# A change to a kernel

A Trainium2 kernel in raw Bass. Each change is traced through the code before it is run; then its result is given, and at the end why.

## The inputs

From the reference program:

~~~python
kernel_name = 'mk_seq_postln_d2_jaxref_r8_4c3368'
~~~

The reference program's inputs, by name, type and shape:

~~~text
L0_attn_x: float32 [4, 1024, 128]
L0_attn_w_qkv: float32 [8, 16, 48]
L0_attn_w_proj: float32 [8, 16, 16]
L0_attn_b_proj: float32 [128]
L0_ffn_W_router: float32 [128, 8]
L0_ffn_b_router: float32 [8]
L0_ffn_W1: float32 [8, 128, 512]
L0_ffn_b1: float32 [8, 512]
L0_ffn_W2: float32 [8, 512, 128]
L0_ffn_b2: float32 [8, 128]
L1_attn_a: float32 [128]
L1_attn_b: float32 [128]
L1_attn_out_w: float32 [128, 128]
L1_attn_out_b: float32 [128]
L1_attn_n1_w: float32 [128]
L1_attn_n2_w: float32 [128]
L1_attn_w1_w: float32 [512, 128]
L1_attn_w1_b: float32 [512]
L1_attn_w2_w: float32 [512, 128]
L1_attn_w2_b: float32 [512]
L1_attn_w3_w: float32 [128, 512]
L1_attn_w3_b: float32 [128]
L1_ffn_wqkv: float32 [2, 128, 1536]
L1_ffn_q_scale: float32 [2, 64]
L1_ffn_k_scale: float32 [2, 64]
L1_ffn_wo: float32 [2, 512, 128]
L1_ffn_ln_g: float32 [2, 128]
L1_ffn_ln_b: float32 [2, 128]
L1_ffn_w1: float32 [2, 128, 682]
L1_ffn_b1: float32 [2, 682]
L1_ffn_w2: float32 [2, 341, 128]
L1_ffn_b2: float32 [2, 128]
~~~

## The kernel

This version passes the check below. Parts that the changes do not touch are left out, as marked.

~~~python
from contextlib import ExitStack
import numpy as np
import concourse.bass as bass
from concourse import mybir
ALU = mybir.AluOpType
ACT = mybir.ActivationFunctionType
AX = mybir.AxisListType
F32 = mybir.dt.float32
BF16 = mybir.dt.bfloat16
U32 = mybir.dt.uint32
P = 128
B, N, C = 4, 1024, 128
T = B * N
NT = T // P
NS = T // 512
TB = N // P
H0, D0, G0 = 16, 8, 8
HG = 4
# ... lines 19 to 27 left out
L2, H2, DH, WINDOW = 2, 8, 64, 64
INNER = H2 * DH
PAIRS = H2 // 2
# ... lines 31 to 34 left out
LNS = 2 * NS
EPS = 1e-5
class Chain:
    def __init__(self, eng, sem, settled):
        self.settled = settled
        self.eng, self.sem, self.base, self.n, self.done = eng, sem, 0, 0, 0
    def loop(self, turn, per):
        self.done += self.n
        self.base, self.n, self.per = self.done + turn * per, 0, per
    def close(self, turns):
        assert self.n == self.per, (self.n, self.per)
        self.done += turns * self.per
        self.base, self.n = self.done, 0
    def link(self, ins, settle=False):
        self.n += 1
        ins.then_inc(self.sem, 1)
        self.eng.wait_ge(self.sem, self.base + self.n)
        if settle:
            self.settle()
    def settle(self):
        self.eng.nop().then_inc(self.settled, 1)
# ... lines 56 to 65 left out
def network_kernel(nc, d, out):
    ctx = ExitStack()
    with ctx:
# ... lines 69 to 74 left out
        PS = ctx.enter_context(nc.psum_tensor("PS", [P, 8, 512], F32))
        parts_dram = nc.dram_tensor("parts_dram", [2, 3, B * P, N], BF16, kind="Internal").ap()
        max_dram = nc.dram_tensor("max_dram", [NBUF, 3, HG * N], BF16, kind="Internal").ap()
        x_tm = sb("x_tm", [P, NT, C])
# ... lines 79 to 161 left out
        x5 = sb("x5", [P, NT, C], at=lo)
# ... lines 163 to 175 left out
        yl = sb("yl", [P, 2, 4, C], at=lo)
        xl = sb("xl", [P, 2, 4, C], at=lo)
        st6l = sb("st6l", [P, 2, 4, 6], at=lo)
        mvl = sb("mvl", [P, 2, 4, 2], at=lo)
        rsl = sb("rsl", [P, 2, 4], at=lo)
# ... lines 181 to 216 left out
        (cm_ready, experts_loaded, out_stored) = \
            sems("cm_ready experts_loaded out_stored")
        (dve_chain, pool_chain, dve_settled, pool_settled) = \
# ... lines 220 to 229 left out
        (late_loaded, yl_ready, var3_ready, rstd3_ready, xl_ready, xlT_done, h_ready, kept) = \
            sems("late_loaded yl_ready var3_ready rstd3_ready xl_ready xlT_done h_ready kept")
# ... lines 232 to 242 left out
        xcm_loaded = [sem(f"xcm_loaded{b}") for b in range(B)]
        parts_stored = [[sem(f"parts_stored{b}_{w}") for w in "qk"] for b in range(B)]
# ... lines 245 to 255 left out
        def split_parts(eng, b, w, rest, done, n):
            src, to = qk32[:, b % 2, w, :], parts[:, b % 2, w, :, :]
# ... lines 258 to 260 left out
            eng.tensor_copy(to[:, 0, :], src).then_inc(done, 1)
            eng.wait_ge(done, n + 1)
            eng.tensor_tensor(rest, src, to[:, 0, :], ALU.subtract).then_inc(done, 1)
            eng.wait_ge(done, n + 2)
            eng.tensor_copy(to[:, 1, :], rest).then_inc(done, 1)
            eng.wait_ge(done, n + 3)
            eng.tensor_tensor(to[:, 2, :], rest, to[:, 1, :], ALU.subtract).then_inc(done, 1)
# ... lines 268 to 287 left out
        def norm_stats(dve, ch, src, st, mvx, h, ready, square=None):
            for t in range(4):
                ins = dve.bn_stats(st[:, h, t, :], src[:, t, :])
            ch.link(ins, settle=True)
            for t in range(4):
                ins = dve.bn_aggr(mvx[:, h, t, :], st[:, h, t, :])
            if square is not None:
                ch.link(ins)
                ch.link(dve.tensor_tensor(square[:, h, :], mvx[:, h, :, 0], mvx[:, h, :, 0], ALU.mult))
                ins = dve.tensor_tensor(mvx[:, h, :, 1], mvx[:, h, :, 1], square[:, h, :], ALU.add)
            ins.then_inc(ready, 1)
        def rstds(pool, ch, pairs, base, ready, done, mvx, r):
            def pair(i):
                ch.loop(i, 2)
                for h in range(2):
                    pool.wait_ge(ready, base + i * 2 + h + 1)
# ... lines 304 to 319 left out
        def expert_tiles(eng, tile, ch=None, per=0):
# ... lines 321 to 324 left out
            with eng.Fori(0, B - 2) as it:
                if ch is not None:
                    ch.loop(it, per)
                both(it + 1, it, False)
            if ch is not None:
                ch.close(B - 2)
            both(B - 1, B - 2, True)
        def wide_tiles(eng, tile, ch=None, per=0):
            def both(b, last):
                tile(b, 0, (b, 1))
                tile(b, 1, None if last else (b + 1, 0))
            with eng.Fori(0, B - 1) as b:
                if ch is not None:
                    ch.loop(b, 2 * per)
                both(b, False)
            if ch is not None:
                ch.close(B - 1)
            both(B - 1, True)
        NORMED = 3
        def tile_steps(eng, step, ch=None, per=0):
            for i in range(4):
                step(i, i, True, i >= 1, i >= 2)
            with eng.Fori(0, NT // 4 - 2) as it:
                if ch is not None:
                    ch.loop(it, 4 * per)
                for r in range(4):
                    step(it * 4 + (4 + r), r, True, True, True)
            if ch is not None:
                ch.close(NT // 4 - 2)
            for i in range(NT - 4, NT + 2):
                step(i, i % 4, i < NT, i <= NT, True)
        def settle(eng):
            eng.nop().then_inc(act_settled, 1)
# ... lines 358 to 362 left out
        def _(sp):
            for b in range(B):
                sp.dma_start(xcm[:, b * N:(b + 1) * N], d["x_cm"][:, b * N:(b + 1) * N]).then_inc(xcm_loaded[b], 16)
                if b == 0:
                    sp.wait_ge(blocks_zeroed, 2)
                    for g in range(G0):
                        sp.dma_start(wq_bd[g * CG:(g + 1) * CG, 3 * g * CG:3 * (g + 1) * CG], d["w_qkv"][g])\
                          .then_inc(wq_loaded, 16)
            for w in range(2):
                sp.wait_ge(split, 4 * w + 4)
                store_parts(sp, 0, w)
            for one in parts_stored[0]:
                sp.wait_ge(one, 16)
            sp.wait_ge(rows_filled, 3)
            def load_stack(g, u):
                for i in range(3):
                    for j in range(3):
                        r = (3 * i + j) * D0
                        for dst, w, part in ((qst, 0, i), (kst, 1, j)):
                            src = parts_dram[w, part, bass.ds(g * (HG * D0), HG * D0), :]\
                                .rearrange("(h d) t -> d h t", d=D0)
                            sp.dma_start(dst[r:r + D0, u, :, :], src).then_inc(stack_loaded[u], 16)
            def turn_max(it, u, used):
                sp.wait_ge(ring_used, used)
                sp.dma_start(max_dram[u].rearrange("s (r t) -> (s r) t", t=P), mT[:]).then_inc(max_stored, 16)
                sp.wait_ge(max_stored, 16 * (it * NBUF + u) + 16)
                sp.dma_start(qst[ZROWS:SROWS, u, :, :], max_dram[u].rearrange("s (h t) -> s h t", h=HG))\
# ... lines 390 to 392 left out
            for g in range(G0):
                sp.dma_start(wp_bd[g * CG:(g + 1) * CG, g * CG:(g + 1) * CG], d["w_proj"][g])\
                  .then_inc(weights_loaded, 16)
            for dst, src in ((bp_row[:], d["b_proj"].partition_broadcast(P)), (wr[:], d["w_router"]),
# ... lines 397 to 399 left out
                sp.dma_start(dst, src).then_inc(weights_loaded, 16)
            sp.dma_start(x_tm[:], d["x_tm"]).then_inc(x_loaded, 16)
            turn_max(0, 0, 65)
            for stored in parts_stored[1:]:
                for one in stored:
                    sp.wait_ge(one, 16)
            def body(it, u, used, phase, nxt, aft):
                if aft:
                    it2, u2 = later(it, u, 2)
                    sp.wait_ge(st_ready, (it * NBUF + u) * (2 * HG * TB) + 1)
# ... lines 410 to 413 left out
            attention_bodies(sp, body)
            sp.wait_ge(out_norm, 2 * NG + 1)
            for e in range(NE):
                sp.dma_start(w1s[:, e, :], d["moe_w1"][:, e, :]).then_inc(experts_loaded, 16)
                sp.dma_start(w2s[:, e, :, :], d["moe_w2"][:, e, :, :]).then_inc(experts_loaded, 16)
            for dst, src in ((ow[:], d["out_w"]), (ob_row[:], d["out_b"].partition_broadcast(P)),
                             (w3b_row[:], d["w3_b"].partition_broadcast(P)), (wu[:], d["w1_w"]), (wg[:], d["w2_w"]),
                             (w3[:], d["w3_w"]), (gu_b[:], d["gu_b"])):
                sp.dma_start(dst, src).then_inc(mid_loaded, 16)
            sp.wait_ge(z_added, NS + 1)
            for dst, src in ((wl[:], d["wqkv"]), (wo[:], d["wo"]), (ff1[:], d["ff1"]), (ff2[:], d["ff2"]), (ffb1[:], d["ffb1"]),
# ... lines 425 to 433 stand in the diff
            pool.memset(wq_bd[:], 0.0).then_inc(blocks_zeroed, 1)
            pool.memset(wp_bd[:], 0.0).then_inc(blocks_zeroed, 1)
            for t in (ident, identb):
                ch.link(pool.memset(t[:], 0.0))
                pool.affine_select(out=t[:], in_=t[:], compare_op=ALU.not_equal, fill=1.0, base=0,
                                   pattern=[[-1, P]], channel_multiplier=1).then_inc(const_ready, 1)
            pool.memset(neghalf[:], -0.5).then_inc(const_ready, 1)
            for t, base in ((onward, 1), (carry, 1 - P)):
                ch.link(pool.memset(t[:], 0.0))
                pool.affine_select(out=t[:], in_=t[:], compare_op=ALU.not_equal, fill=1.0, base=base,
# ... lines 444 to 453 left out
            for b in range(1, B):
                for w in range(2):
                    split_parts(pool, b, w, res[:, 1, :], split_late, 8 * (b - 1) + 4 * w)
            def rstd_of(ready, done, count, mvx, r, h):
                pool.wait_ge(ready, count)
                ch.settle()
                ch.link(pool.tensor_scalar(r[:, h, :], mvx[:, h, :, 1], EPS, None, ALU.add))
# ... lines 461 to 465 left out
            def beside_experts(b, h, after, before):
                if before is not None and h == 0:
                    ssm_rstds(before, (0, 1))
                if after is not None:
                    rstd_of(var_ready, rstd_ready, after[0] * 2 + after[1] + 1, mv, rstd, after[1])
                if before is not None and h == 0:
# ... lines 472 to 474 left out
            ssm_rstds(B - 1, (0, 1, 2))
            rstds(pool, ch, B, 0, var3_ready, rstd3_ready, mvl, rsl)
# ... lines 477 to 479 left out
            for l in range(L2):
                def step(i, r, proj, scores, output):
                    n, u = l * NT + i, r % 2
                    if proj:
                        pool.wait_ge(qpart_ready, n + 1)
                        wait(pool, qT_done, n)
                        pool.tensor_tensor(qkr[:, 0, :], prod[:, 0, 0, :], prod[:, 0, 1, :], ALU.add).then_inc(q_rot, 1)
                        pool.wait_ge(kpart_ready, n + 1)
                        ch.link(pool.tensor_tensor(ksum[:], prod[:, 1, 0, :], prod[:, 1, 1, :], ALU.add))
                        pool.wait_ge(ssq_ready, 2 * n + 1)
                        ch.settle()
# ... lines 491 to 494 left out
                        pool.tensor_tensor(qkr[:, 1, :].rearrange("p (h c) -> p h c", h=H2),
                                           ksum[:].rearrange("p (h c) -> p h c", h=H2),
                                           rqk[:, u, 1, :].unsqueeze(2).broadcast_to([P, H2, DH]), ALU.mult)\
                            .then_inc(k_rot, 1)
                        pool.wait_ge(ssq_ready, 2 * n + 2)
                        ch.settle()
                        ch.link(pool.tensor_scalar(rin[:, 0, :], ssq[:, u, 0, :], 1e-24, 1.0 / QK_SCALE ** 2,
                                                   ALU.max, ALU.mult))
# ... lines 503 to 506 left out
                rstds(pool, ch, B, (l + 1) * NS, var3_ready, rstd3_ready, mvl, rsl)
            rstds(pool, ch, B, (L2 + 1) * NS, var3_ready, rstd3_ready, mvl, rsl)
        @block.scalar
        def _(act):
            for credit in (o_evac, h_ready):
                act.nop().then_inc(credit, 1)
            def qk_out(b):
# ... lines 514 to 517 left out
                act.activation(qk32[:, p2, 0, :], PS[:, 0:2, :].rearrange("p a b -> p (a b)"), ACT.Copy,
                               scale=float(D0) ** -0.5).then_inc(q_evac, 1)
                act.wait_ge(k_done, b + 1)
                act.activation(qk32[:, p2, 1, :], PS[:, 2:4, :].rearrange("p a b -> p (a b)"), ACT.Copy)\
                   .then_inc(k_evac, 1)
            def v_out(b):
                act.wait_ge(v_done, b + 1)
                for t in range(2):
                    act.activation(
                        v_all[:, b * HG:(b + 1) * HG, 4 * t:4 * t + 4, :].rearrange("p g t c -> p t g c"),
                        PS[:, 4 + t, :].rearrange("p (t g c) -> p t g c", t=4, g=HG), ACT.Copy)\
                       .then_inc(v_evac, 1)
            for b in range(B - 1):
                qk_out(b)
                v_out(b)
            v_out(B - 1)
            for b in range(1, B):
# ... lines 535 to 537 left out
                if b == 1:
                    qk_out(B - 1)
# ... lines 540 to 552 left out
            def body(it, u, used, phase, nxt, aft):
# ... lines 554 to 560 left out
                for t in range(2):
                    act.activation(osb[:, 512 * t:512 * t + 512], PS[:, VALUES + t, :], ACT.Copy)\
                       .then_inc(o_evac, 1)
            attention_bodies(act, body)
            def prepare(k, b, h):
                n = b * 2 + h
                if k == 0:
                    act.wait_ge(oT_done, n + 1)
                    act.activation(ocm[:, h, :], PS[:, TURNS, :], ACT.Copy).then_inc(ocm_ready, 1)
                if k == 2:
                    act.wait_ge(x1T_done, n + 1)
                    act.activation(xc[:, h, :], PS[:, TURNS, :], ACT.Copy).then_inc(xc_ready, 1)
                    act.activation(x_cm[:, bass.ds(b * N + h * 512, 512)], PS[:, TURNS, :], ACT.Copy)\
# ... lines 574 to 577 left out
                if k == 4:
                    act.wait_ge(wT_done, n + 1)
                    act.activation(wT[:, h, :], PS[0:NE, TURNS, :], ACT.Copy).then_inc(wT_ready, 1)
# ... lines 581 to 585 left out
            def ssm_input(b):
                act.wait_ge(moe_added, (b + 1) * (2 * NE) + 2)
                for h in range(2):
                    act.wait_ge(z_ready, b * 2 + 1)
                    settle(act)
                    act.activation(yin[:, h, :, :], x_tm[:, bass.ds(b * TB + h * 4, 4), :], ACT.Copy)\
                       .then_inc(yin_ready, 1)
            def experts(b, h, after, before):
                for e in range(NE):
# ... lines 595 to 600 left out
                    if e == 0 and h == 0 and before is not None:
                        ssm_input(before)
                    if after is not None and e - 1 in STEP_AFTER:
                        prepare(STEP_AFTER[e - 1], *after)
                if after is not None:
                    prepare(STEP_AFTER[NE - 1], *after)
            expert_tiles(act, experts)
            ssm_input(B - 1)
            with act.Fori(0, NS) as i:
                for t in range(H1):
                    act.wait_ge(g_done, i * H1 + t + 1)
                    act.wait_ge(gate_done, i * H1 + t + 1)
                    act.activation(sg[:, t % 2, :], PS[:, t % 2, :], ACT.Silu, bias=gu_b[:, 1, t:t + 1])\
                       .then_inc(silu_done, 1)
            act.wait_ge(z_added, NS + 1)
            def to_shifted(b, h, base):
                act.wait_ge(xlT_done, base + b * 2 + h + 1 + 1)
                settle(act)
                act.activation(h_all[0:64, b, h * 512:h * 512 + 512], PS[0:64, 4 * h, :], ACT.Copy)
# ... lines 620 to 630 stand in the diff
            def keep_tile(i, u):
                at = (i % TB) * P
                act.activation(hs[:, u, :], h_all[:, i // TB, bass.ds(at, P)], ACT.Copy).then_inc(hs_ready, 1)
            for l in range(L2):
                act.wait_ge(h_ready, (l + 1) * NS + 1)
                def step(i, r, proj, scores, output):
                    n, u = l * NT + i, r % 2
                    if scores:
                        act.wait_ge(qT_done, n)
                        wait(act, sc_done, 2 * (n - 1))
                        for k in range(2):
                            rows = slice(64 * k, 64 * k + 64)
                            ins = act.activation(qz[rows, :, k, :],
                                                 PS[rows, 5, :].rearrange("p (c t) -> p c t", c=PAIRS), ACT.Copy)
                        ins.then_inc(qz_ready, 1)
                    if proj:
# ... lines 647 to 652 left out
                        act.activation(vring[:, r, :], PS[:, 2, :], ACT.Copy).then_inc(v_kept, 1)
                        if not (isinstance(i, int) and i == NT - 1):
                            keep_tile(i + 1, 1 - u)
                    if output:
                        for c in (0, 2):
                            act.wait_ge(pT_done, 4 * (n - 2) + c + 1)
                            wait(act, pv_done, 4 * (n - 2) + c - 1)
                            act.activation(pT[:, 0, :, :, :].rearrange("p a b c -> p (a b c)"), PS[:, 5, :], ACT.Copy)\
                               .then_inc(pTa_ready, 1)
                    for c in range(2):
# ... lines 663 to 672 left out
                        if output and c == 0:
                            act.wait_ge(pv_done, 4 * (n - 2) + 4)
                            wait(act, wo_done, n - 2)
                            act.activation(oT[:].rearrange("p c t -> p (c t)"), PS[:, 7, :], ACT.Copy)\
# ... lines 677 to 679 left out
                with act.Fori(0, NS) as i:
                    for t in range(HF):
                        k = l * NS * HF + i * HF + t
# ... lines 683 to 686 left out
                act.wait_ge(ff_added, (l + 1) * NS + 1)
                fb = (l + 1) * NS
                if l + 1 < L2:
                    with act.Fori(0, B) as b:
                        for h in range(2):
                            act.wait_ge(xlT_done, fb + b * 2 + 1)
                            settle(act)
                            act.activation(yl[:, h, :, :], x_tm[:, bass.ds(b * TB + h * 4, 4), :], ACT.Copy)\
                               .then_inc(yl_ready, 1)
# ... lines 696 to 698 left out
        def _(pe):
            for credit in (av_done, xlT_done, ff_done):
# ... lines 701 to 703 left out
            for b in range(B):
# ... lines 705 to 719 left out
            pe.wait_ge(v_evac, 2 * B)
            ring = {"base": 0, "phase": 0, "n": 0}
            def ring_slot():
                if not (isinstance(ring["base"], int) and ring["base"] + ring["n"] < 3):
                    pe.wait_ge(ring_used, ring["base"] + ring["n"] - 2)
# ... lines 725 to 772 left out
            pe.wait_ge(q_evac, B)
            pe.wait_ge(k_evac, B)
# ... lines 775 to 853 left out
            def experts(b, h, after, before):
                i = b * 2 + h
                def between(slot):
                    n = None if after is None else after[0] * 2 + after[1]
                    if before is not None and slot == 2:
                        pe.wait_ge(acc_ready, i + 1)
                        if n is not None:
                            pe.wait_ge(var_ready, n + 1)
                        ssm(0 if h == 0 else 2, before)
                    if before is not None and slot == 5 and h == 0:
# ... lines 864 to 866 left out
                    if after is not None and slot in STEP_AFTER:
                        if before is not None and slot == 3:
# ... lines 869 to 872 left out
                        if before is not None and slot == 6 and h == 0:
                            pe.wait_ge(var2_ready, before * 6 + 6)
                        prepare(STEP_AFTER[slot], *after)
                def up(e):
                    for t in range(HE):
                        pe.wait_ge(relu_done, (i * NE + e) * HE + t + 1)
                        pe.matmul(PS[:, t, :], w1s[:, e, t * P:(t + 1) * P], x_cm[:, bass.ds(i * 512, 512)],
# ... lines 880 to 897 left out
            for k in range(3):
                ssm(k, B - 1)
            pe.wait_ge(xn_ready, NS)
            pe.wait_ge(z_ready, NS + 1)
            pe.nop().then_inc(mlp_done, 1)
            with pe.Fori(0, NS) as i:
                for t in range(H1):
                    pe.wait_ge(gate_done, i * H1 + t + 1)
                    for w, done, bank in ((wg, g_done, 0), (wu, u_done, 2)):
                        pe.matmul(PS[:, bank + t % 2, :], w[:, t * P:(t + 1) * P], x_n[:, bass.ds(i * 512, 512)],
                                  start=True, stop=True).then_inc(done, 1)
                pe.wait_ge(gate_done, i * H1 + H1 + 2)
                wait(pe, z_added, i + 1)
                for t in range(4):
                    for k in range(H1):
                        mm = pe.matmul(PS[:, 4, t * P:(t + 1) * P], hm[:, k, t * P:(t + 1) * P], w3[:, k, :],
# ... lines 914 to 926 stand in the diff
                    n, u = l * NT + i, r % 2
                    j, m, w = n - 1, n - 2, 1 - u
                    if scores:
                        pe.wait_ge(q_rot, j + 1)
                        wait(pe, pTa_ready, 2 * m)
                        turn4(pe, 5, lambda c: qkr[:, 0, c * P:(c + 1) * P], qT_done)
                        pe.wait_ge(k_rot, j + 1)
                        wait(pe, pTd_ready, 2 * m)
                        turn4(pe, 6, lambda c: qkr[:, 1, c * P:(c + 1) * P], kT_done)
                    if proj:
                        pe.wait_ge(hs_ready, n + 1)
# ... lines 938 to 944 left out
                    def half_scores(c):
# ... lines 946 to 948 left out
                        for h in range(4 * c, 4 * c + 4):
                            to = PS[:, 3 + h % 4 // 2, (h % 2) * 192:(h % 2) * 192 + 192]
                            pe.matmul(to, identb[:], mask[:, (i - 1) % TB, :], start=True, stop=False)
                            mm = pe.matmul(to, qz[:, h // 2, h % 2, :], kwin[:, w, h // 2, 64:256],
# ... lines 953 to 1002 left out
                def shifted(b, h):
                    n, tile0 = l * NS + b * 2 + h, b * TB + h * 4
                    wait(pe, n_ready, n)
                    at_x = bass.ds(tile0, 4)
                    pe.matmul(four(NORMED)[:, :, 0:64], ident[:], x_tm[:, at_x, 0:64], start=True, stop=True)
                    pe.matmul(four(NORMED)[:, :, 64:P], onward[:], x_tm[:, at_x, 64:P], start=True, stop=False)
                    first = 1 - h
                    pe.matmul(four(NORMED)[:, first:4, 64:P], carry[:], x_tm[:, bass.ds(tile0 - h, 4 - first), 64:P],
                              start=False, stop=True).then_inc(moved_done, 1)
                def turned(b, h):
                    pe.wait_ge(xl_ready, (l + 1) * NS + b * 2 + h + 1)
                    turn4(pe, NORMED, lambda t: xl[:, h, t, :], xrT_done)
                def forward(b, h, after):
                    i = b * 2 + h
                    pe.wait_ge(n_ready, l * NS + i + 1)
                    if after is not None:
                        shifted(*after)
                    for t in range(HF):
                        k = l * NS * HF + i * HF + t
                        pe.wait_ge(fgate_done, k + 1)
                        for g, done, bank in ((1, fg_done, t), (0, fa_done, 5 + t)):
                            pe.matmul(PS[:, bank, :], ff1[:, l, g, t * P:(t + 1) * P], n_all[:, bass.ds(i * 512, 512)],
                                      start=True, stop=True).then_inc(done, 1)
                    if after is not None:
                        turned(*after)
                    pe.wait_ge(fgate_done, l * NS * HF + i * HF + 2 * HF)
                    wait(pe, ff_added, l * NS + i + 1)
                    for t in range(4):
                        for k in range(HF):
                            mm = pe.matmul(PS[:, 4, t * P:(t + 1) * P], hf[:, k, t * P:(t + 1) * P], ff2[:, l, k, :],
                                           start=(k == 0), stop=(k == HF - 1))
                    mm.then_inc(ff_done, 1)
                shifted(0, 0)
# ... lines 1036 to 1042 stand in the diff
            for credit in (out_norm, z_ready, z_added, ff_added):
                dve.nop().then_inc(credit, 1)
            ch = Chain(dve, dve_chain, dve_settled)
            for w in range(2):
                split_parts(dve, 0, w, res[:, 0, :], split, 4 * w)
            def fill_v(g, u):
                src = v_all[:, g, :, :].rearrange("p t (h c) -> p t h c", h=HG)
                dve.tensor_scalar(vaug[:, u, :, :, 0:D0], src, 1.0, None, ALU.mult).then_inc(vaug_ready, 1)
            dve.wait_ge(vaug_filled, 1)
            dve.wait_ge(v_evac, 2)
            fill_v(0, 0)
# ... lines 1054 to 1058 left out
            def split_max(it, u, used):
# ... lines 1060 to 1062 left out
                dve.tensor_scalar(mneg[:, 1, :], mneg[:, 0, :], -1.0, None, ALU.mult).then_inc(maxsplit, 1)
# ... lines 1064 to 1066 left out
                dve.tensor_tensor(mneg[:, 2, :], mneg[:, 1, :], mparts[:, 0, :], ALU.subtract).then_inc(maxsplit, 1)
# ... lines 1068 to 1070 left out
                dve.tensor_tensor(mparts[:, 2, :], mneg[:, 2, :], mparts[:, 1, :], ALU.subtract).then_inc(maxsplit, 1)
# ... lines 1072 to 1082 left out
            dve.wait_ge(v_evac, 2 * B)
            def body(it, u, used, phase, nxt, aft):
# ... lines 1085 to 1089 left out
                for n, (what, i) in enumerate(ring_uses(nxt, aft, True)):
                    bank = ring_bank(phase + n)
                    if what in ("next", "after"):
# ... lines 1093 to 1097 left out
                    elif what == "out":
# ... lines 1099 to 1101 left out
                        dve.tensor_tensor(o_all[:, g, i, :, :].rearrange("p t (h c) -> p t h c", h=HG),
                                          ps[:, :, :, 0:D0], orec[:, i, :, :, :].broadcast_to([P, 4, HG, D0]), ALU.mult)\
                           .then_inc(ring_used, 1)
                        dve.nop().then_inc(out_norm, 1)
            def body_chained(it, u, used, phase, nxt, aft):
                if not isinstance(it, int):
                    if u == 0:
                        ch.loop(it, NBUF * 3)
                elif u == NFULL % NBUF and it == NFULL // NBUF:
                    ch.close(NFULL // NBUF)
# ... lines 1112 to 1114 left out
            def prepare(k, b, h):
                n = b * 2 + h
                if k == 0:
                    src = o_all[:, bass.ds(b * HG, HG), h, :, :].rearrange("p g t c -> p t g c")
                    dve.tensor_scalar(ost[:, h, :, :].rearrange("p t (g c) -> p t g c", g=HG), src, 1.0, None,
                                      ALU.mult).then_inc(ost_ready, 1)
                if k == 1:
                    dve.wait_ge(proj_done, n + 1)
                    ch.link(dve.tensor_tensor(y1[:, h, :, :], four(PRODUCTS), x_tm[:, bass.ds(b * TB + h * 4, 4), :],
                                              ALU.add))
                    ch.link(dve.tensor_tensor(y1[:, h, :, :], y1[:, h, :, :], every4(bp_row[:]), ALU.add))
                    for t in range(4):
                        ins = dve.bn_stats(st6[:, h, t, :], y1[:, h, t, :])
                    ch.link(ins, settle=True)
# ... lines 1129 to 1132 left out
                    for t in range(4):
                        ins = dve.tensor_scalar(xs[:, h, t, :], y1[:, h, t, :], mv[:, h, t, 0:1],
                                                rstd[:, h, t:t + 1], ALU.subtract, ALU.mult)
                    ins.then_inc(x1_ready, 1)
                if k == 3:
                    dve.wait_ge(route_done, n + 1)
                    ch.link(dve.tensor_tensor(lg[:, h, :, :], PS[:, PRODUCTS, 0:4 * NE].rearrange("p (t e) -> p t e", t=4),
                                              br_row[:].unsqueeze(1).broadcast_to([P, 4, NE]), ALU.add), settle=True)
# ... lines 1141 to 1143 left out
                    dve.tensor_tensor(gap[:, h, :], v8[:, h, :, 1], v8[:, h, :, 0], ALU.subtract).then_inc(gap_ready, 1)
# ... lines 1145 to 1151 left out
                    ch.link(dve.tensor_tensor(wpair[:, h, 1, :], wpair[:, h, 0, :], e2[:, h, :], ALU.mult))
# ... lines 1153 to 1156 left out
                    for j in range(2):
                        ins = dve.tensor_tensor(hot[:, h, j, :, :], hot[:, h, j, :, :],
                                                wpair[:, h, j, :].unsqueeze(2).broadcast_to([P, 4, NE]), ALU.mult)
                    ch.link(ins)
                    ch.link(dve.tensor_tensor(wts[:, h, :, :], hot[:, h, 0, :, :], hot[:, h, 1, :, :], ALU.add))
                    dve.tensor_copy(w_all[:, bass.ds(b * TB + h * 4, 4), :], wts[:, h, :, :]).then_inc(wts_ready, 1)
                if k == 5:
                    dve.wait_ge(b2_done, n + 1)
                    dve.tensor_tensor(x_tm[:, bass.ds(b * TB + h * 4, 4), :], four(PRODUCTS), xs[:, h, :, :], ALU.add)\
# ... lines 1166 to 1173 left out
            def ssm(k, b):
                if k == 0:
                    dve.wait_ge(z_ready, b * 2 + 1)
                    for h in range(2):
                        dve.wait_ge(yin_ready, b * 2 + h + 1)
                        norm_stats(dve, ch, yin[:, h, :, :], st6d, mvd, h, var2_ready)
                    for h in range(2):
                        dve.wait_ge(rstd2_ready, b * 6 + h + 1)
                        for t in range(4):
                            ins = dve.tensor_scalar(x2[:, h, t, :], yin[:, h, t, :], mvd[:, h, t, 0:1],
                                                    rsd[:, h, t:t + 1], ALU.subtract, ALU.mult)
                        ch.link(ins)
                        norm_stats(dve, ch, x2[:, h, :, :], st6d, mvd, h, var2_ready, sqd)
                    for h in range(2):
                        dve.wait_ge(rstd2_ready, b * 6 + 2 + h + 1)
                        for t in range(4):
                            ins = dve.tensor_scalar(xr[:, h, t, :], x2[:, h, t, :], rsd[:, h, t:t + 1], None, ALU.mult)
                        ins.then_inc(xr_ready, 1)
                if k == 1:
                    for h in range(2):
                        dve.wait_ge(xrT_done, b * 2 + h + 1)
                        ins = dve.tensor_scalar(u_cm[:, h * 512:h * 512 + 512], PS[:, TURNS + h, :], cols1[:, 2:3], cols1[:, 1:2],
                                                ALU.mult, ALU.mult)
                    ch.link(ins)
                    dve.tensor_tensor_scan(y_cm[:], a_tanh[:].broadcast_to([P, N]), u_cm[:], 0.0, ALU.mult, ALU.add)\
                       .then_inc(scanned, 1)
                if k == 2:
                    for h in range(2):
                        dve.wait_ge(ssm_done, b * 2 + h + 1)
                        ch.link(dve.tensor_tensor(x3[:, h, :, :], four(TURNS + h), x2[:, h, :, :], ALU.add))
                        ch.link(dve.tensor_tensor(x3[:, h, :, :], x3[:, h, :, :], every4(ob_row[:]), ALU.add))
                        norm_stats(dve, ch, x3[:, h, :, :], st6d, mvd, h, var2_ready, sqd)
                    for h in range(2):
                        dve.wait_ge(rstd2_ready, b * 6 + 4 + h + 1)
                        for t in range(4):
                            ins = dve.tensor_scalar(xr[:, h, t, :], x3[:, h, t, :], rsd[:, h, t:t + 1], None, ALU.mult)
                        ins.then_inc(xr_ready, 1)
                    for h in range(2):
                        ch.link(dve.tensor_tensor(x2[:, h, :, :], x2[:, h, :, :], x3[:, h, :, :], ALU.add))
                        dve.tensor_tensor(x_tm[:, bass.ds(b * TB + h * 4, 4), :], x2[:, h, :, :], every4(w3b_row[:]), ALU.add)\
                           .then_inc(z_ready, 1)
                if k == 3:
                    for h in range(2):
                        dve.wait_ge(xrT2_done, b * 2 + h + 1)
                        dve.tensor_scalar(x_n[:, bass.ds(b * N + h * 512, 512)], PS[:, TURNS + h, :], cols1[:, 3:4], None,
                                          ALU.mult).then_inc(xn_ready, 1)
            def experts(b, h, after, before):
                i = b * 2 + h
                dve.wait_ge(acc_ready, i + 1)
                if after is not None:
                    prepare(0, *after)
                if before is not None and h == 0:
                    ssm(0, before)
                for e in range(NE):
# ... lines 1228 to 1230 left out
                    for t in range(4):
                        x = x_tm[:, i * 4 + t, :]
                        ins = dve.scalar_tensor_tensor(out=x, in0=PS[:, 4 + e % 2, t * P:(t + 1) * P],
                                                       scalar=w_all[:, i * 4 + t, e:e + 1], in1=x,
                                                       op0=ALU.mult, op1=ALU.add)
                    ins.then_inc(moe_added, 1)
                    if before is not None and e in (2, 5):
# ... lines 1238 to 1241 left out
                    if after is not None and e and e in STEP_AFTER:
                        prepare(STEP_AFTER[e], *after)
            expert_tiles(dve, experts, ch, 2 * PREP_LINKS + SSM_LINKS)
            for k in range(4):
                ssm(k, B - 1)
            dve.nop().then_inc(gate_done, 2)
            with dve.Fori(0, NS) as i:
                for t in range(H1):
                    dve.wait_ge(u_done, i * H1 + t + 1)
                    dve.wait_ge(silu_done, i * H1 + t + 1)
                    dve.wait_ge(mlp_done, i + 1)
                    dve.scalar_tensor_tensor(out=hm[:, t, :], in0=PS[:, 2 + t % 2, :], scalar=gu_b[:, 0, t:t + 1],
                                             in1=sg[:, t % 2, :], op0=ALU.add, op1=ALU.mult).then_inc(gate_done, 1)
                dve.wait_ge(mlp_done, i + 2)
                x = x_tm[:, bass.ds(i * 4, 4), :]
# ... lines 1257 to 1280 stand in the diff
                for k in range(2):
                    qs = qks[:, l, k, :]
                    ins = dve.tensor_tensor(rotl[:, 2 * k, :, :], rot[:, 2 * k, :, :],
                                            qs.unsqueeze(1).broadcast_to([P, TB, DH]), ALU.mult)
                    for a, b2 in ((0, 32), (32, 0)):
                        ins = dve.tensor_tensor(rotl[:, 2 * k + 1, :, a:a + 32], rot[:, 2 * k + 1, :, a:a + 32],
                                                qs[:, b2:b2 + 32].unsqueeze(1).broadcast_to([P, TB, 32]), ALU.mult)
                ch.link(ins)
                def step(i, r, proj, scores, output):
                    n, u = l * NT + i, r % 2
                    j, m, w = n - 1, n - 2, 1 - u
                    def parts(k, ready, rotated):
                        dve.wait_ge(sq_ready, 2 * n + k + 1)
                        wait(dve, rotated, n)
                        src = PS[:, k, :].rearrange("p (h c) -> p h c", h=H2)
                        a, b2 = (prod[:, k, x, :].rearrange("p (h c) -> p h c", h=H2) for x in range(2))
                        dve.tensor_tensor(a, src, rotl[:, 2 * k, i % TB, :].unsqueeze(1).broadcast_to([P, H2, DH]),
                                          ALU.mult)
                        for to, of in ((0, 32), (32, 0)):
                            ins = dve.tensor_tensor(b2[:, :, to:to + 32], src[:, :, of:of + 32],
                                                    rotl[:, 2 * k + 1, i % TB, to:to + 32].unsqueeze(1)
                                                    .broadcast_to([P, H2, 32]), ALU.mult)
                        ins.then_inc(ready, 1)
                    def squares(k):
                        dve.tensor_reduce(ssq[:, u, k, :], sqb[:, k, :].rearrange("p (h c) -> p h c", h=H2),
                                          AX.X, ALU.add).then_inc(ssq_ready, 1)
# ... lines 1307 to 1311 left out
                    def half_max(c):
# ... lines 1313 to 1317 left out
                        dve.scalar_tensor_tensor(out=nb[:, w, hh], in0=mx2[:, w, hh], scalar=-1.0,
                                                 in1=rqk[:, w, 0, hh], op0=ALU.mult, op1=ALU.mult)\
                           .then_inc(max_ready, 1)
                    def half_norm(c, tile, side):
# ... lines 1322 to 1325 left out
                        dve.tensor_tensor(p, p, rrec[:, side, hh].unsqueeze(2).broadcast_to([P, 4, 192]), ALU.mult)\
                           .then_inc(pn_ready, 1)
                    if scores:
                        dve.wait_ge(kT_done, j + 1)
                        wait(dve, sc_done, 2 * j)
                        src = PS[:, 6, :].rearrange("p (c t) -> p c t", c=PAIRS)
                        dve.tensor_copy(kwin[:, w, :, 128:256], src)
                        dve.tensor_copy(kwin[:, u, :, 64:128], src[:, :, 64:128]).then_inc(kwin_ready, 1)
# ... lines 1334 to 1352 left out
                    if output:
                        dve.wait_ge(wo_done, m + 1)
                        x = x_tm[:, i - 2, :]
                        dve.tensor_tensor(x, PS[:, 7, 0:C], x, ALU.add).then_inc(xw_ready, 1)
                tile_steps(dve, step, ch, 4)
                dve.wait_ge(xw_ready, (l + 1) * NT)
                vb = (l + 1) * NS
                def normed_stats(b, h):
                    dve.wait_ge(moved_done, l * NS + b * 2 + h + 1)
                    norm_stats(dve, ch, four(NORMED), st6l, mvl, h, var3_ready)
                def normed(b, h):
                    dve.wait_ge(rstd3_ready, vb + b * 2 + h + 1)
                    for t in range(4):
                        ins = dve.tensor_scalar(xl[:, h, t, :], four(NORMED)[:, t, :], mvl[:, h, t, 0:1],
                                                rsl[:, h, t:t + 1], ALU.subtract, ALU.mult)
                    ins.then_inc(xl_ready, 1)
                def normed_turned(b, h):
                    dve.wait_ge(xrT_done, NS + l * NS + b * 2 + h + 1)
                    dve.tensor_scalar(n_all[:, bass.ds(b * N + h * 512, 512)], PS[:, NORMED, :],
                                      lgb[:, 0, l:l + 1], lgb[:, 1, l:l + 1], ALU.mult, ALU.add).then_inc(n_ready, 1)
                if l == 0:
                    dve.nop().then_inc(fgate_done, HF)
                def forward(b, h, after):
                    i = b * 2 + h
                    if after is not None:
                        normed_stats(*after)
                    for t in range(HF):
                        k = l * NS * HF + i * HF + t
                        dve.wait_ge(fa_done, k + 1)
                        dve.wait_ge(gelu_done, k + 1)
                        wait(dve, ff_done, l * NS + i + 1)
                        dve.scalar_tensor_tensor(out=hf[:, t, :], in0=PS[:, 5 + t, :], scalar=ffb1[:, l, 0, t:t + 1],
                                                 in1=sgf[:, t, :], op0=ALU.add, op1=ALU.mult).then_inc(fgate_done, 1)
                        if t == 0 and after is not None:
                            normed(*after)
                    if after is not None:
                        normed_turned(*after)
                    dve.wait_ge(ff_done, l * NS + i + 1 + 1)
                    x = x_tm[:, bass.ds(i * 4, 4), :]
                    ch.link(dve.tensor_tensor(x, four(4), x, ALU.add))
                    dve.tensor_tensor(x, x, every4(ffb2[:, l, :]), ALU.add).then_inc(ff_added, 1)
                normed_stats(0, 0)
                normed(0, 0)
# ... lines 1396 to 1415 stand in the diff
    inside = (k >= q) & (k <= q + WINDOW)
    mask = np.zeros((P, TB, 192), np.float32)
    mask[:] = np.where(inside, 0.0, MASKED)[:, None, :]
    mask[:, 0, :] = np.where(inside & (k >= WINDOW), 0.0, MASKED)
    f = np.float32
    half = np.arange(0, DH, 2, dtype=f)
    inv = (f(1.0) / np.power(f(10000.0), half / f(DH))).astype(f)
    t = np.arange(N, dtype=f)
    ang = t[:, None] * inv[None, :]
    base = (half + f(0.4 * DH)) / f(1.4 * DH)
    power = (t - f(N // 2)) / f(WINDOW // 2)
    scale = np.power(base[None, :], power[:, None]).astype(f)
# ... lines 1428 to 1439 left out
def layout(i):
# ... lines 1441 to 1447 left out
    a["x_tm"] = x.reshape(NT, P, C).transpose(1, 0, 2)
# ... lines 1449 to 1462 left out
    a["wo"] = i["L1_ffn_wo"].reshape(L2, PAIRS, P, C).transpose(2, 0, 1, 3)
    a["ff1"] = padded(i["L1_ffn_w1"].transpose(1, 0, 2).reshape(C, L2, 2, hid), HF * P)
    a["ff2"] = padded(i["L1_ffn_w2"].transpose(0, 2, 1), HF * P).reshape(L2, C, HF, P).transpose(3, 0, 2, 1)
    a["ffb1"] = padded(i["L1_ffn_b1"].reshape(L2, 2, hid), HF * P).reshape(L2, 2, HF, P).transpose(3, 0, 1, 2)
# ... lines 1467 to 1470 left out
def kernel(**inputs):
# ... lines 1472 to 1484 left out
    return r.results[0]["out_tokens"].transpose(1, 0, 2).reshape(B, N, C)
~~~

## The check

Each version is built for the chip and then run in the instruction-level simulator with its race detector on. The run must end, and the outputs must be finite and agree with the reference within bounds. A version can fail by a data race, a semaphore race, a deadlock, NaN or inf, wrong values, a read of memory that it has not written, or a refusal by the build. The simulator fills memory that was never written with NaN and refuses most reads of bytes that still belong to an earlier tile. The race detector takes semaphore waits and drains, with what follows from them, as order. Queue order serves between TensorE's matmuls and transposes, except in the row-tile case below; on another engine it does not order a compute instruction's write after an earlier compute instruction's read, whatever the distance. It also counts as data races, when nothing orders them, two engines on one PSUM bank and 32-partition quadrant, reads included; two matmuls from different row tiles of one tiling mode into one bank and quadrant; and two Pool instructions in which different Q7 cores both read or both write the same 16 partitions, the cores being counted from each operand's start partition. A wait on an engine's compute instruction covers its earlier compute instructions. Most reads of SBUF or PSUM bytes last written under another tensor's name are refused, padding included.

## Change 1, to the kernel above

~~~diff
--- before.py
+++ after.py
@@ -425,9 +425,10 @@
                              (ffb2[:], d["ffb2"].partition_broadcast(P)), (lgb[:], d["lgb"]), (mask[:], d["mask"]),
                              (rot[:], d["rot"]), (qks[:], d["qks"].partition_broadcast(P))):
                 sp.dma_start(dst, src).then_inc(late_loaded, 16)
-            sp.wait_ge(kept, LNS + NS)
-            sp.dma_start(out, x_tm[:]).then_inc(out_stored, 16)
-            sp.wait_ge(out_stored, 16)
+            for b in range(B):
+                sp.wait_ge(kept, LNS + 2 * b + 2)
+                sp.dma_start(out[:, b * TB:(b + 1) * TB, :], x_tm[:, b * TB:(b + 1) * TB, :]).then_inc(out_stored, 16)
+            sp.wait_ge(out_stored, 16 * B)
         @block.gpsimd
         def _(pool):
             ch = Chain(pool, pool_chain, pool_settled)
@@ -620,11 +621,6 @@
                 act.activation(h_all[64:P, b, h * 512 + 1:h * 512 + 513], PS[64:P, 4 * h, :], ACT.Copy)\
                    .then_inc(h_ready, 1)
             with act.Fori(0, B) as b:
-                for h in range(2):
-                    act.wait_ge(xlT_done, b * 2 + 1)
-                    settle(act)
-                    act.activation(yl[:, h, :, :], x_tm[:, bass.ds(b * TB + h * 4, 4), :], ACT.Copy)\
-                       .then_inc(yl_ready, 1)
                 for h in range(2):
                     to_shifted(b, h, 0)
             act.wait_ge(late_filled, 1)
@@ -914,13 +910,13 @@
                                        start=(k == 0), stop=(k == H1 - 1))
                 mm.then_inc(mlp_done, 1)
             pe.wait_ge(late_loaded, 16 * 10)
-            def turned_inputs(src, ready, base):
+            def turned_inputs(src, ready, count, base):
                 with pe.Fori(0, B) as b:
                     for h in range(2):
-                        pe.wait_ge(ready, base + b * 2 + h + 1)
+                        pe.wait_ge(ready, count + b * 2 + h + 1)
                         wait(pe, h_ready, base + b * 2 + 1)
                         turn4(pe, 4 * h, lambda t: src[:, h, t, :], xlT_done)
-            turned_inputs(xl, xl_ready, 0)
+            turned_inputs(xl, xl_ready, 0, 0)
             pe.wait_ge(h_ready, NS + 1)
             for l in range(L2):
                 def step(i, r, proj, scores, output):
@@ -1036,7 +1032,7 @@
                 turned(0, 0)
                 wide_tiles(pe, forward)
                 if l + 1 < L2:
-                    turned_inputs(yl, yl_ready, (l + 1) * NS)
+                    turned_inputs(yl, yl_ready, l * NS, (l + 1) * NS)
                     pe.wait_ge(h_ready, (l + 2) * NS + 1)
         @block.vector
         def _(dve):
@@ -1257,24 +1253,24 @@
                 dve.tensor_tensor(x, four(4), x, ALU.add).then_inc(z_added, 1)
             dve.wait_ge(z_added, NS + 1)
             ch.link(dve.memset(h_all[64:P, :, 0:1], 0.0))
-            with dve.Fori(0, B) as b:
-                ch.loop(b, 2)
-                for h in range(2):
-                    dve.wait_ge(yl_ready, b * 2 + h + 1)
-                    norm_stats(dve, ch, yl[:, h, :, :], st6l, mvl, h, var3_ready)
-                for h in range(2):
-                    dve.wait_ge(rstd3_ready, b * 2 + h + 1)
-                    for t in range(4):
-                        ins = dve.tensor_scalar(xl[:, h, t, :], yl[:, h, t, :], mvl[:, h, t, 0:1],
-                                                rsl[:, h, t:t + 1], ALU.subtract, ALU.mult)
-                    ins.then_inc(xl_ready, 1)
-                dve.wait_ge(xl_ready, b * 2 + 2)
-                for h in range(2):
-                    for to in (x5, x_tm):
-                        dve.tensor_scalar(to[:, bass.ds(b * TB + h * 4, 4), :], xl[:, h, :, :], 1.0, None, ALU.mult)\
-                           .then_inc(kept, 1)
-                dve.wait_ge(kept, b * 4 + 4)
-            ch.close(B)
+            def input_stats(b, h):
+                norm_stats(dve, ch, x_tm[:, bass.ds(b * TB + h * 4, 4), :], st6l, mvl, h, var3_ready)
+            def input_norm(b, h, after):
+                n, at_x = b * 2 + h, bass.ds(b * TB + h * 4, 4)
+                if after is not None:
+                    input_stats(*after)
+                dve.wait_ge(rstd3_ready, n + 1)
+                dve.wait_ge(xlT_done, n + 1)
+                for t in range(4):
+                    ins = dve.tensor_scalar(xl[:, h, t, :], x_tm[:, b * TB + h * 4 + t, :], mvl[:, h, t, 0:1],
+                                            rsl[:, h, t:t + 1], ALU.subtract, ALU.mult)
+                ins.then_inc(xl_ready, 1)
+                dve.wait_ge(xl_ready, n + 1)
+                for to in (x5, x_tm):
+                    dve.tensor_scalar(to[:, at_x, :], xl[:, h, :, :], 1.0, None, ALU.mult).then_inc(kept, 1)
+                dve.wait_ge(kept, 2 * n + 2)
+            input_stats(0, 0)
+            wide_tiles(dve, input_norm, ch, 1)
             dve.wait_ge(late_loaded, 16 * 10)
             dve.wait_ge(late_filled, 1)
             for l in range(L2):
@@ -1396,20 +1392,21 @@
                 normed_turned(0, 0)
                 wide_tiles(dve, forward, ch, 1 + 1)
             dve.wait_ge(ff_added, L2 * NS + 1)
-            with dve.Fori(0, B) as b:
-                ch.loop(b, 2 + 2)
-                for h in range(2):
-                    at_x = bass.ds(b * TB + h * 4, 4)
-                    ch.link(dve.tensor_tensor(yl[:, h, :, :], x_tm[:, at_x, :], x5[:, at_x, :], ALU.add))
-                    norm_stats(dve, ch, yl[:, h, :, :], st6l, mvl, h, var3_ready)
-                for h in range(2):
-                    dve.wait_ge(rstd3_ready, (L2 + 1) * NS + b * 2 + h + 1)
-                    for t in range(4):
-                        ins = dve.tensor_scalar(x_tm[:, b * TB + h * 4 + t, :], yl[:, h, t, :], mvl[:, h, t, 0:1],
-                                                rsl[:, h, t:t + 1], ALU.subtract, ALU.mult)
-                    ins.then_inc(kept, 1)
-                dve.wait_ge(kept, LNS + b * 2 + 2)
-            ch.close(B)
+            def last_stats(b, h):
+                at_x = bass.ds(b * TB + h * 4, 4)
+                ch.link(dve.tensor_tensor(yl[:, h, :, :], x_tm[:, at_x, :], x5[:, at_x, :], ALU.add))
+                norm_stats(dve, ch, yl[:, h, :, :], st6l, mvl, h, var3_ready)
+            def last_norm(b, h, after):
+                if after is not None:
+                    dve.wait_ge(kept, LNS + b * 2 + h)
+                    last_stats(*after)
+                dve.wait_ge(rstd3_ready, (L2 + 1) * NS + b * 2 + h + 1)
+                for t in range(4):
+                    ins = dve.tensor_scalar(x_tm[:, b * TB + h * 4 + t, :], yl[:, h, t, :], mvl[:, h, t, 0:1],
+                                            rsl[:, h, t:t + 1], ALU.subtract, ALU.mult)
+                ins.then_inc(kept, 1)
+            last_stats(0, 0)
+            wide_tiles(dve, last_norm, ch, 2)
 def shape_constants():
     q = np.arange(P)[:, None]
     k = np.arange(192)[None, :]
~~~

### Trace

1. The hunks, in order.
 - SP tail: one store of `x_tm` becomes four, block `b` waiting on `kept >= LNS + 2*b + 2`; the end wait is `out_stored >= 16*B`.
 - ScalarE: the copies of `x_tm` into `yl` before the first layer go, with their `yl_ready` increments and `xlT_done` waits.
 - PE: `turned_inputs` takes a `count` for the ready semaphore apart from `base` for `h_ready`. The calls are (`xl_ready`, 0, 0) and (`yl_ready`, `l*NS`, `(l+1)*NS`).
 - VectorE input norm: it reads `x_tm` directly, runs statistics one half ahead through `wide_tiles(..., ch, 1)`, and gains a wait on `xlT_done`. It touches `st6l`, `mvl`, `rsl`, `xl`, `x5`, `x_tm`.
 - VectorE last norm: the same pipelining with `per` 2, on `yl`, `x_tm`, `x5`, and a wait `kept >= LNS + b*2 + h`.

2. SP stores. `NS` is 8, `B` 4, `LNS` 16, `TB` 8. The input phase adds two to `kept` per half over eight halves, which gives 16. The last phase adds one per half, on the fourth `tensor_scalar`. For b=0 the wait is 18, met after halves 0 and 1; b=2 waits 22; b=3 waits 24. Could a later half meet an earlier wait? Only VectorE increments `kept`, in order, so 18 means tiles 0 to 7 are written. Later VectorE writes go to tiles 8 and up, disjoint from the block being stored. The four stores add 64, the awaited value. The returned array is transposed as [P, NT, C], so the middle slice matches.

3. The ScalarE removal. `yl_ready` used to reach 8 before the layers; now it starts at 0. Its remaining printed increments are in the `l + 1 < L2` block, eight for l=0. PE waits `l*NS + b*2 + h + 1`: 1 for the first half and 8 for the last, exactly the copies made. `h_ready` keeps base 8: with its credit it holds 9 after the first eight halves, and b=0 waits 9. ScalarE's own `xlT_done >= fb + b*2 + 1` counts PE turns, still eight before that phase. Counts close.

4. Waits lost with the removed block. VectorE formerly reached its first `st6l`, `xl` and `x5` writes through `yl_ready`. These sit at `lo`, possibly over older buffers; the layout lines are left out. What still orders them is `dve.wait_ge(z_added, NS + 1)`. The eighth add follows `mlp_done >= 9`, so every PE matmul of that phase is finished, and `silu_done` puts ScalarE's last Silu behind it. Pool's `rstd2_ready` work was awaited in `ssm`. The adds into `x_tm` are covered by the wait itself. Nothing from the MLP phase is left unordered.

5. Chain counts. `norm_stats` without `square` links once. `input_stats(0, 0)` makes one link before the loop; `Chain.loop` folds it into `done`. One turn calls `input_stats(b, 1)` and `input_stats(b + 1, 0)`: two links, and `2 * per` is 2, so the assertion in `close` holds. After three turns, `both(B - 1, True)` adds one link. In the last phase `last_stats` links twice, so a turn has four, equal to `2 * 2`.

6. Deadlock in the input phase? Tile (0,0): stats(0,0), stats(0,1), then `rstd3_ready >= 1`. Pool waits `var3_ready` for 1 and 2 and both are on their way, so even a pool that took both halves first would proceed. `xlT_done >= n + 1` at n=0 is met by PE's credit. At n=1 it needs 2, the turn of half 0: PE waits `late_loaded >= 160` (SP issues those after `z_added`), `xl_ready >= 1` and `h_ready >= 1`, a credit. At n=2 it needs 3, the turn of half 1, with `h_ready >= 1` again. At n=3 the turn of half 2 needs `h_ready >= 3`, both ScalarE copies of b=0, which need `xlT_done` 2 and 3. At n=7 it needs 8, the turn of half 6, which needs `h_ready >= 7`. No link waits on a later VectorE instruction.

7. Buffers in the input phase. The Trainium skill's VectorE page says a same-engine dependency needs a semaphore, so each reuse is followed.
 - `st6l[:, 0]` is rewritten for (b+1,0) inside tile (b,1). Its reader `bn_aggr` (b,0) raised `var3_ready`, pool answered with `rstd3_ready`, and tile (b,0) waited for that.
 - `mvl[:, 0]` and `rsl[:, 0]` are read by the four `tensor_scalar`s of (b,0); `dve.wait_ge(xl_ready, n + 1)` follows before stats(b+1,0). Pool rewrites `rsl[:, 0]` only after that half's `var3_ready`.
 - `xl[:, h]` is read by PE for half n-2 and by the two copies. `xlT_done >= n + 1` covers turns through n-1, stricter than needed; `kept >= 2*n + 2` covers the copies.
 - `x_tm` is overwritten after `bn_stats` (linked) and after the normalization read (`xl_ready`). ScalarE no longer reads it here.
 These close. Pool scratch in the left-out part of `rstds` cannot be traced; two halves of one pair could already follow each other there.

8. PSUM. Turns write bank 0 (h=0) and bank 4 (h=1). Before the first turn, `xl_ready >= 1` carries VectorE's wait on `z_added`, hence the last reads of banks 0 and 4. For b=1, `h_ready >= 3` means ScalarE has copied both halves; the increment sits on the second activation of each. The memset of `h_all` column 0 is linked before `xl_ready`, so it reaches ScalarE through PE.

9. The last phase. Tile (b,1) waits `kept >= 16 + 2*b + 1`, so the (b,0) norm has finished reading `yl[:, 0]` and `mvl[:, 0]`; then stats(b+1,0) rewrite them. Tile (b,0) with b=1 waits 18, covering (0,1), before rewriting half 1. At b=0 the value 16 is already there and half 1 is idle. `st6l` is covered by the `rstd3_ready` of the previous same-h tile. Within a half, the add into `yl` is linked, so `bn_stats` reads settled data, and `x_tm` has been read before it is overwritten. `rstd3_ready` starts at 24, matching the input phase's 8 plus 16 for two layers. For the last tile `after` is None, and its `rstd3_ready` wait is 32.

10. First writers and operands. `yl` is now first written by ScalarE at the end of l=0 and by VectorE in `last_stats`, each before its reader. `x5` is written for all tiles before the last phase. All new VectorE operands are fp32 SBUF tiles starting at partition 0, with per-partition scalars as before. One form is new: `src[:, t, :]` on a view already cut with a dynamic `bass.ds`. It is ordinary further indexing, and rearranged dynamic views already occur (`o_all`). The indices `b * TB + h * 4 + t` and `(b + 1)` forms already occur in loops.

11. Values. Statistics are taken from the same numbers that ScalarE formerly copied, before `x_tm` is overwritten, and each half writes the same results to `x5` and `x_tm`. The last norm is algebraically unchanged.

12. Weighing. No count, order or buffer reuse in the printed lines breaks. The riskiest new access is `xl[:, h]` being rewritten while PE may still transpose it; `dve.wait_ge(xlT_done, n + 1)` closes it. Residual doubt lies in the unseen `rstds` body and the dynamic view. The forecast is a pass.

Verdict before the run: it passes the check (chance of passing: 88 in 100).

### Result

The version passed the check.

## Why change 1 passed

A near version failed with a data race:

~~~text
RaceCondition: Single-core race (core 0)
WRITE(yl) without proper synchronization with prior op READ(yl) which is DVE instruction #3956, but this WRITE is only synchronized with DVE instructions through #3951.
Prior Instruction I-18993 : DVE TensorScalarPtr out=[dt.float32@x_tm_set:R[DVE_tmp_18991][[4096, 128], [1, 128]]] in=[dt.float32@yl_set:[[1024, 128], [1, 128]], dt.float32@mvl_set:[[16, 128], [1, 1]], dt.float32@rsl_set:[[8, 128], [1, 1]]] op0=AluOpType.subtract reverse0=False op1=AluOpType.mult reverse1=False apply_transpose=False is_tensor_scalar_addr=False is_scalar_tensor_tensor=False is_tensor_tensor_scan=False negate_second_output=False 
[cut]
~~~

From that version to this one (the hunks that bear on the fault; 3 others are left out):

~~~diff
--- before.py
+++ after.py
@@ -1259,22 +1254,22 @@
             dve.wait_ge(z_added, NS + 1)
             ch.link(dve.memset(h_all[64:P, :, 0:1], 0.0))
-            with dve.Fori(0, B) as b:
-                ch.loop(b, 2)
-                for h in range(2):
-                    dve.wait_ge(yl_ready, b * 2 + h + 1)
-                    norm_stats(dve, ch, yl[:, h, :, :], st6l, mvl, h, var3_ready)
-                for h in range(2):
-                    dve.wait_ge(rstd3_ready, b * 2 + h + 1)
-                    for t in range(4):
-                        ins = dve.tensor_scalar(xl[:, h, t, :], yl[:, h, t, :], mvl[:, h, t, 0:1],
-                                                rsl[:, h, t:t + 1], ALU.subtract, ALU.mult)
-                    ins.then_inc(xl_ready, 1)
-                dve.wait_ge(xl_ready, b * 2 + 2)
-                for h in range(2):
-                    for to in (x5, x_tm):
-                        dve.tensor_scalar(to[:, bass.ds(b * TB + h * 4, 4), :], xl[:, h, :, :], 1.0, None, ALU.mult)\
-                           .then_inc(kept, 1)
-                dve.wait_ge(kept, b * 4 + 4)
-            ch.close(B)
+            def input_stats(b, h):
+                norm_stats(dve, ch, x_tm[:, bass.ds(b * TB + h * 4, 4), :], st6l, mvl, h, var3_ready)
+            def input_norm(b, h, after):
+                n, at_x = b * 2 + h, bass.ds(b * TB + h * 4, 4)
+                if after is not None:
+                    input_stats(*after)
+                dve.wait_ge(rstd3_ready, n + 1)
+                dve.wait_ge(xlT_done, n + 1)
+                for t in range(4):
+                    ins = dve.tensor_scalar(xl[:, h, t, :], x_tm[:, b * TB + h * 4 + t, :], mvl[:, h, t, 0:1],
+                                            rsl[:, h, t:t + 1], ALU.subtract, ALU.mult)
+                ins.then_inc(xl_ready, 1)
+                dve.wait_ge(xl_ready, n + 1)
+                for to in (x5, x_tm):
+                    dve.tensor_scalar(to[:, at_x, :], xl[:, h, :, :], 1.0, None, ALU.mult).then_inc(kept, 1)
+                dve.wait_ge(kept, 2 * n + 2)
+            input_stats(0, 0)
+            wide_tiles(dve, input_norm, ch, 1)
             dve.wait_ge(late_loaded, 16 * 10)
             dve.wait_ge(late_filled, 1)
@@ -1404,4 +1399,5 @@
             def last_norm(b, h, after):
                 if after is not None:
+                    dve.wait_ge(kept, LNS + b * 2 + h)
                     last_stats(*after)
                 dve.wait_ge(rstd3_ready, (L2 + 1) * NS + b * 2 + h + 1)
~~~

The place most likely to break is the last norm, now run one half ahead. Tile `(b, 1)` calls `last_stats(b + 1, 0)`, whose `tensor_tensor` writes `yl[:, 0]` just after tile `(b, 0)` read it in four `tensor_scalar`s. The line that keeps it right is `dve.wait_ge(kept, LNS + b * 2 + h)`. At b=0, h=1 it asks for 17: 16 from the input phase plus the increment on the fourth `tensor_scalar` of tile (0,0). By the check's rule, a wait on an engine's compute instruction covers its earlier compute instructions, so all four reads are done.

The near version lacks that line. Its message names I-18993, a TensorScalarPtr reading `yl` with `mvl` and `rsl` into `x_tm`: the last norm's read, DVE #3956. The write is ordered only through #3951. The writer is cut from the message, but in the printed code the only write of `yl` that can follow this read is the add in `last_stats`. The deciding rule is the check's: outside TensorE, queue order does not order a compute instruction's write after an earlier compute instruction's read. The old loop had `dve.wait_ge(kept, LNS + b * 2 + 2)` here.

The input phase has its own guards: `dve.wait_ge(xl_ready, n + 1)` before statistics are rewritten, and `dve.wait_ge(xlT_done, n + 1)` with `dve.wait_ge(kept, 2 * n + 2)` before `xl[:, h]` is.

The trace in hindsight. The forecast was right. Step 9 decided it: it takes `kept >= 16 + 2*b + 1` at tile `(b,1)` and names the `yl[:, 0]` and `mvl[:, 0]` reads it covers. Step 12 ranked `xl[:, h]` as riskiest; the near run shows the `yl` reuse as an actual failure without its line.

Step 7 overstates its source: "a same-engine dependency needs a semaphore". The VectorE page states this for a read after a write; for a write after a read the rule is the check's. Its conclusions stand.

Step 4 leaned on the unseen layout at `lo`, steps 7 and 12 on the unseen `rstds` body. The pass settles those doubts for the simulator, along with the dynamic view of step 10; behaviour on a chip is not run.

To carry over. When a two-half loop is pipelined so that the next half's statistics run early, check that each rewritten buffer's last same-engine read is covered by a semaphore wait or an explicit drain placed before the early write, as the wait on `kept` is before `last_stats`.
